# A change to a kernel

A Trainium2 kernel in Tile for eight cores. Each change is traced through the code before it is run; then its result is given, and at the end why.

## The inputs

From the reference program:

~~~python
kernel_name = 'mk_adj_resnorm_d2_adj_r2_7364a3'
~~~

The reference program's inputs, by name, type and shape, before any split over the cores:

~~~text
x: bfloat16 [16, 512, 512]
adj: bfloat16 [16, 512, 512]
L0_gnn_Wq: bfloat16 [512, 512]
L0_gnn_Wk: bfloat16 [512, 512]
L0_gnn_Wv: bfloat16 [512, 512]
L0_gnn_Wo: bfloat16 [512, 512]
L1_gnn_router_w: bfloat16 [512, 4]
L1_gnn_router_b: bfloat16 [4]
L1_gnn_expert_w: bfloat16 [4, 512, 512]
L1_gnn_bn_gamma: bfloat16 [4, 512]
L1_gnn_bn_beta: bfloat16 [4, 512]
~~~

## The kernel

This version passes the check below.

~~~python
import concourse.bass as bass
import concourse.replica_groups as rg
from concourse import mybir
from concourse.libnrt import PhysicalAddress
from concourse.masks import make_identity
AF = mybir.ActivationFunctionType
ALU = mybir.AluOpType
AX = mybir.AxisListType
F32 = mybir.dt.float32
BF = mybir.dt.bfloat16
I32 = mybir.dt.int32
ENG = mybir.EngineType
NB = 2
D = 512
C = 4
H = 16
SCALE = 512 ** -0.5
EPS = 1e-5
ALL = ("core_a", "core_b", "hbm")
def input_shard_spec():
    return {"x": (ALL, None, None), "adj": (ALL, None, None)}
def _phys(logical):
    return PhysicalAddress.from_phys(rg.logical_to_physical_core_id(logical, 0))
def _mask(a, b):
    return rg.get_dma_mask_from_physical(a.phys, b.phys)
def kernel(tc, ins, outs):
    nc = tc.nc
    out = outs[0]
    x, adj = ins["x"], ins["adj"]
    PS = bass.MemoryType.PSUM
    from contextlib import ExitStack
    with ExitStack() as st:
        const = st.enter_context(tc.tile_pool(name="const", bufs=1))
        big = st.enter_context(tc.tile_pool(name="big", bufs=1))
        work = st.enter_context(tc.tile_pool(name="work", bufs=6))
        small = st.enter_context(tc.tile_pool(name="small", bufs=8))
        psS = st.enter_context(tc.tile_pool(name="psS", bufs=3, space=PS))
        psO = st.enter_context(tc.tile_pool(name="psO", bufs=1, space=PS))
        psM = st.enter_context(tc.tile_pool(name="psM", bufs=1, space=PS))
        nc.scalar.preload_act_table_set("natural_log_exp_and_others")
        def nat(ap):
            return ap.rearrange("(c p) d -> p c d", p=128)
        xn = [big.tile([128, C, D], BF, name=f"xn{b}") for b in range(NB)]
        an = [big.tile([128, C, D], BF, name=f"an{b}", tag=f"an{b}") for b in range(NB)]
        wn = {k: big.tile([128, C, D], BF, name=f"wn_{k}", tag=f"wn_{k}") for k in "qkvo"}
        Wd = {k: nat(ins["L0_gnn_W" + k][:, :]) for k in "qkvo"}
        nc.sync.dma_start(out=xn[0][:], in_=nat(x[0]))
        for k in "qk":
            nc.sync.dma_start(out=wn[k][:], in_=Wd[k])
        nc.sync.dma_start(out=an[0][:], in_=nat(adj[0]))
        nc.sync.dma_start(out=wn["v"][:], in_=Wd["v"])
        nc.sync.dma_start(out=xn[1][:], in_=nat(x[1]))
        nc.sync.dma_start(out=an[1][:], in_=nat(adj[1]))
        nc.sync.dma_start(out=wn["o"][:], in_=Wd["o"])
        rw = const.tile([128, C, 4], BF, name="rw")
        rb = const.tile([128, 4], BF, name="rb")
        gb = const.tile([8, D], BF, name="gb")
        nc.gpsimd.dma_start(out=rw[:], in_=ins["L1_gnn_router_w"].rearrange("(c p) e -> p c e", p=128))
        nc.gpsimd.dma_start(
            out=rb[:], in_=ins["L1_gnn_router_b"].rearrange("(o e) -> o e", o=1).broadcast_to([128, 4]))
        nc.gpsimd.dma_start(out=gb[0:4, :], in_=ins["L1_gnn_bn_gamma"][:, :])
        nc.gpsimd.dma_start(out=gb[4:8, :], in_=ins["L1_gnn_bn_beta"][:, :])
        ident = const.tile([128, 128], BF, name="ident")
        make_identity(nc, ident[:])
        ones = const.tile([128, 32], BF, name="ones")
        nc.vector.memset(ones[:], 1.0)
        iota = const.tile([128, 4], F32, name="iota")
        for e in range(4):
            nc.vector.memset(iota[:, e:e + 1], float(e))
        WT = {k: const.tile([128, C, D], BF, name=f"WT_{k}") for k in "qkvo"}
        gbT = const.tile([128, C, 8], F32, name="gbT")
        xT = [big.tile([128, C, D], BF, name=f"xT{b}", tag=f"xT{b}") for b in range(NB)]
        aT = [big.tile([128, C, D], BF, name=f"aT{b}") for b in range(NB)]
        E = [big.tile([128, C, D], BF, name=f"E{b}") for b in range(NB)]
        QT = [big.tile([128, C, D], BF, name=f"QT{b}", tag=f"QT{b}") for b in range(NB)]
        KT = [big.tile([128, C, D], BF, name=f"KT{b}", tag=f"KT{b}") for b in range(NB)]
        V = [big.tile([128, C, D], BF, name=f"V{b}", tag=f"V{b}") for b in range(NB)]
        oT = [big.tile([128, C, D], BF, name=f"oT{b}") for b in range(NB)]
        x1 = [big.tile([128, C, D], BF, name=f"x1_{b}", tag=f"V{b}") for b in range(NB)]
        YT = [big.tile([128, C, D], BF, name=f"YT{b}", tag=f"xT{b}") for b in range(NB)]
        gT = [big.tile([128, C, D], BF, name=f"gT{b}", tag=f"an{b}") for b in range(NB)]
        We = [big.tile([128, C, D], BF, name=f"We{b}", tag="wn_" + "qk"[b]) for b in range(NB)]
        NST = 32
        stat = const.tile([128, NST], F32, name="stat")
        nc.vector.memset(stat[:], 0.0)
        oneh = [const.tile([128, 4], F32, name=f"oneh{b}") for b in range(NB)]
        eps = const.tile([128, 1], F32, name="eps")
        nc.vector.memset(eps[:], EPS)
        ones_f = const.tile([128, 128], F32, name="ones_f")
        nc.vector.memset(ones_f[:], 1.0)
        mode = ["S"]
        rot = [0]
        def bank(shape, dt, name):
            rot[0] += 1
            if mode[0] == "S" and rot[0] % 4:
                return psS.tile(shape, dt, name=name, tag="S")
            return psM.tile(shape, dt, name=name, tag="mm")
        def copy(eng, out, in_):
            if eng == "a":
                nc.scalar.copy(out=out, in_=in_)
            else:
                nc.vector.tensor_copy(out=out, in_=in_)
        def t_x(b, kc, eng="v"):
            tp = bank([128, D], BF, "tp")
            for c in range(C):
                nc.tensor.transpose(tp[:, c * 128:(c + 1) * 128], xn[b][:, c, kc * 128:(kc + 1) * 128], ident[:])
            copy(eng, xT[b][:, kc, :], tp[:])
        def t_adj(b, kc):
            tp = bank([128, D], BF, "tp")
            for c in range(C):
                nc.tensor.transpose(tp[:, c * 128:(c + 1) * 128], an[b][:, c, kc * 128:(kc + 1) * 128], ident[:])
            nc.scalar.activation(E[b][:, kc, :], tp[:], AF.Exp, scale=2.0)
            nc.vector.tensor_copy(out=aT[b][:, kc, :], in_=tp[:])
        def t_w(k, c, eng="v"):
            tp = bank([128, C, 128], BF, "tp")
            for kc in range(C):
                nc.tensor.transpose(tp[:, kc, :], wn[k][:, c, kc * 128:(kc + 1) * 128], ident[:])
            copy(eng, WT[k][:, :, c * 128:(c + 1) * 128], tp[:])
        def p_T(dst, w, b, g, eng="v"):
            ps = bank([128, D], F32, "pj")
            for kc in range(C):
                nc.tensor.matmul(ps[:], WT[w][:, kc, g * 128:(g + 1) * 128], xT[b][:, kc, :],
                                 start=kc == 0, stop=kc == C - 1)
            copy(eng, dst[:, g, :], ps[:])
        def p_V(b, mc):
            ps = bank([128, D], F32, "pj")
            for kc in range(C):
                nc.tensor.matmul(ps[:], xT[b][:, kc, mc * 128:(mc + 1) * 128], WT["v"][:, kc, :],
                                 start=kc == 0, stop=kc == C - 1)
            copy("v", V[b][:, mc, :], ps[:])
        cnt = [0]
        S_of, P_of = {}, {}
        def emit_S(u):
            b, g, mc = u
            S_of[u] = [psS.tile([128, 2, D], F32, name="S", tag="S") for _ in range(2)]
            for j in range(4):
                nc.tensor.matmul(S_of[u][j // 2][:, j % 2, :], KT[b][32 * j:32 * j + 32, g, mc * 128:(mc + 1) * 128],
                                 QT[b][32 * j:32 * j + 32, g, :], start=True, stop=True, tile_position=(32 * j, 0))
        def emit_exp(u):
            b, g, mc = u
            P = work.tile([128, C, D], BF, name="P", bufs=7)
            P_of[u] = P
            for hf in range(2):
                es = work.tile([128, 2, D], BF, name="es", bufs=3)
                nc.scalar.activation(es[:], S_of[u][hf][:], AF.Exp, scale=SCALE)
                ebc = E[b][:, mc, :].rearrange("p (o n) -> p o n", o=1).broadcast_to([128, 2, D])
                cnt[0] += 1
                eng = nc.gpsimd if cnt[0] % 3 == 0 else nc.vector
                eng.tensor_tensor(out=P[:, 2 * hf:2 * hf + 2, :], in0=es[:], in1=ebc, op=ALU.mult)
            del S_of[u]
        NH = D // 2
        def emit_PV(b, g, nh):
            os_ps = psO.tile([128, 2, NH], F32, name="os_ps")
            n0 = nh * NH
            for mc in range(C):
                for j in range(4):
                    h = 4 * g + j
                    nc.tensor.matmul(os_ps[32 * j:32 * j + 32, 0, :], V[b][:, mc, h * 32:(h + 1) * 32],
                                     P_of[(b, g, mc)][:, j, n0:n0 + NH],
                                     start=mc == 0, stop=False, tile_position=(0, 32 * j), skip_group_check=True)
                for j in range(4):
                    nc.tensor.matmul(os_ps[32 * j:32 * j + 32, 1, :], ones[:], P_of[(b, g, mc)][:, j, n0:n0 + NH],
                                     start=False, stop=mc == C - 1, tile_position=(0, 32 * j), skip_group_check=True)
            ln = work.tile([128, NH], F32, name="ln", bufs=2)
            nc.scalar.activation(ln[:], os_ps[:, 1, :], AF.Ln)
            nc.scalar.activation(ln[:], ln[:], AF.Exp, scale=-1.0)
            nc.vector.tensor_tensor(out=oT[b][:, g, n0:n0 + NH], in0=os_ps[:, 0, :], in1=ln[:], op=ALU.mult)
        def ln_from(ps, dst, eng="v"):
            s6 = small.tile([128, 6], F32, name="s6")
            nc.vector.bn_stats(out=s6[:], in_=ps[:])
            mv = small.tile([128, 2], F32, name="mv")
            nc.vector.bn_aggr(out=mv[:], in_=s6[:])
            r = small.tile([128, 2], F32, name="rs")
            nc.scalar.activation(r[:, 0:1], mv[:, 1:2], AF.Ln, bias=eps[:])
            nc.scalar.activation(r[:, 0:1], r[:, 0:1], AF.Exp, scale=-0.5)
            nc.vector.scalar_tensor_tensor(out=r[:, 1:2], in0=mv[:, 0:1], scalar=-1.0, in1=r[:, 0:1],
                                           op0=ALU.mult, op1=ALU.mult)
            if eng == "a":
                nc.scalar.activation(dst, ps[:], AF.Identity, scale=r[:, 0:1], bias=r[:, 1:2])
            else:
                nc.vector.tensor_scalar(out=dst, in0=ps[:], scalar1=r[:, 0:1], scalar2=r[:, 1:2],
                                        op0=ALU.mult, op1=ALU.add)
        def oproj(b, c):
            ps = bank([128, D], F32, "z")
            nc.tensor.matmul(ps[:], ident[:], xn[b][:, c, :], start=True, stop=False)
            for g in range(C):
                nc.tensor.matmul(ps[:], oT[b][:, g, c * 128:(c + 1) * 128], WT["o"][:, g, :],
                                 start=False, stop=g == C - 1)
            ln_from(ps, x1[b][:, c, :])
        def router(b):
            xm_ps = bank([128, C], F32, "xm_ps")
            for kc in range(C):
                for c in range(C):
                    nc.tensor.matmul(xm_ps[:, kc:kc + 1], x1[b][:, c, kc * 128:(kc + 1) * 128], ones[:, 0:1],
                                     start=c == 0, stop=c == C - 1)
            xm = small.tile([128, C], F32, name="xm")
            nc.vector.tensor_scalar(out=xm[:], in0=xm_ps[:], scalar1=1.0 / 512, scalar2=None, op0=ALU.mult)
            xr = small.tile([128, C, 4], F32, name="xr", bufs=2)
            nc.vector.tensor_tensor(out=xr[:], in0=rw[:],
                                    in1=xm[:].rearrange("p (c o) -> p c o", o=1).broadcast_to([128, C, 4]),
                                    op=ALU.mult)
            xs = small.tile([128, 4], F32, name="xs")
            nc.vector.tensor_reduce(out=xs[:], in_=xr[:].rearrange("p c e -> p e c"), axis=AX.X, op=ALU.add)
            return xs
        def router2(b, xs):
            sc_ps = bank([128, 4], F32, "sc_ps")
            nc.tensor.matmul(sc_ps[:], ones_f[:], xs[:], start=True, stop=True)
            sc = small.tile([128, 4], F32, name="sc")
            nc.vector.tensor_tensor(out=sc[:], in0=sc_ps[:], in1=rb[:], op=ALU.add)
            mx = small.tile([128, 1], F32, name="mx")
            nc.vector.tensor_reduce(out=mx[:], in_=sc[:], axis=AX.X, op=ALU.max)
            lt = small.tile([128, 4], F32, name="lt")
            nc.vector.tensor_scalar(out=lt[:], in0=sc[:], scalar1=mx[:], scalar2=100.0, op0=ALU.is_lt, op1=ALU.mult)
            nc.vector.tensor_tensor(out=lt[:], in0=lt[:], in1=iota[:], op=ALU.add)
            idx = stat[:, 16 + b:17 + b]
            nc.vector.tensor_reduce(out=idx, in_=lt[:], axis=AX.X, op=ALU.min)
            nc.vector.tensor_scalar(out=oneh[b][:], in0=iota[:], scalar1=idx, scalar2=None, op0=ALU.is_equal)
            ii = small.tile([1, 1], I32, name="ii")
            nc.vector.tensor_copy(out=ii[:], in_=stat[0:1, 16 + b:17 + b])
            rv = nc.sync.value_load(ii[0:1, 0:1], min_val=0, max_val=3)
            src = ins["L1_gnn_expert_w"].rearrange("e (c p) k -> p e c k", p=128)
            nc.sync.dma_start(out=We[b][:], in_=src[:, bass.ds(rv, 1), :, :].rearrange("p o c k -> p (o c) k"))
        def y_mm(b, kc):
            ps = bank([128, D], F32, "y")
            for c in range(C):
                nc.tensor.matmul(ps[:], x1[b][:, c, kc * 128:(kc + 1) * 128], aT[b][:, c, :],
                                 start=c == 0, stop=c == C - 1)
            nc.scalar.copy(out=YT[b][:, kc, :], in_=ps[:])
        def yw(b, k):
            ps = bank([128, D], F32, "yw")
            for dc in range(C):
                nc.tensor.matmul(ps[:], We[b][:, dc, k * 128:(k + 1) * 128], YT[b][:, dc, :],
                                 start=dc == 0, stop=dc == C - 1)
            s6 = small.tile([128, 6], F32, name="s6")
            nc.vector.bn_stats(out=s6[:], in_=ps[:])
            mv = small.tile([128, 2], F32, name="mv")
            nc.vector.bn_aggr(out=mv[:], in_=s6[:])
            o = b * 8 + k
            nc.vector.tensor_copy(out=stat[:, o:o + 1], in_=mv[:, 0:1])
            nc.vector.scalar_tensor_tensor(out=stat[:, o + 4:o + 5], in0=mv[:, 0:1], scalar=mv[:, 0:1],
                                           in1=mv[:, 1:2], op0=ALU.mult, op1=ALU.add)
            nc.scalar.copy(out=gT[b][:, k, :], in_=ps[:])
        def t_gb():
            tpg = bank([128, C, 8], BF, "tpg")
            for kc in range(C):
                nc.tensor.transpose(tpg[:, kc, :], gb[:, kc * 128:(kc + 1) * 128], ident[0:8, 0:8])
            nc.vector.tensor_copy(out=gbT[:], in_=tpg[:])
        jobs = []
        def job(key, cost, fn, *a):
            jobs.append((key, cost, fn, a))
        def QK(b, g, w=True):
            for k, dst in (("q", QT), ("k", KT)):
                if w:
                    job(("qk", b, g), 0.27, t_w, k, g)
            for k, dst in (("q", QT), ("k", KT)):
                job(("qk", b, g), 1.06, p_T, dst[b], k, b, g)
        for kc in range(C):
            job(("E", 0), 0.27, t_adj, 0, kc)
        for c in range(C):
            job(("V", 0), 0.27, t_w, "v", c)
        for mc in range(C):
            job(("V", 0), 1.06, p_V, 0, mc)
        for g in range(1, C):
            QK(0, g)
        for kc in range(C):
            job(("xT", 1), 0.27, t_x, 1, kc)
        QK(1, 0, False)
        for kc in range(C):
            job(("E", 1), 0.27, t_adj, 1, kc)
        for mc in range(C):
            job(("V", 1), 1.06, p_V, 1, mc)
        for g in range(1, C):
            QK(1, g, False)
        for c in range(C):
            job(("wo",), 0.27, t_w, "o", c)
        job(("gb",), 0.1, t_gb)
        for c in range(C):
            job(("o", 0), 1.3, oproj, 0, c)
        xs_of = {}
        def r1(b):
            xs_of[b] = router(b)
        def r2(b):
            router2(b, xs_of[b])
        job(("r", 0), 0.6, r1, 0)
        job(("y", 0), 1.06, y_mm, 0, 0)
        job(("r", 0), 0.1, r2, 0)
        for kc in range(1, C):
            job(("y", 0), 1.06, y_mm, 0, kc)
        for k in range(C):
            job(("yw", 0), 1.06, yw, 0, k)
        def pour(budget=None, upto=None):
            while jobs:
                if upto is not None:
                    if not any(k == upto for k, *_ in jobs):
                        return budget
                elif budget <= 0:
                    return budget
                _, cost, fn, a = jobs.pop(0)
                fn(*a)
                if budget is not None:
                    budget -= cost
            return budget
        units = [(b, g, mc) for b in range(NB) for g in range(C) for mc in range(C)]
        with tc.manual_schedule(engines={ENG.PE}):
            for kc in range(C):
                t_x(0, kc, "av"[kc % 2])
            for k in "qk":
                t_w(k, 0, "a" if k == "q" else "v")
            p_T(QT[0], "q", 0, 0, "a")
            p_T(KT[0], "k", 0, 0, "v")
            pour(upto=("E", 0))
            mode[0] = "M"
            emit_S(units[0])
            emit_exp(units[0])
            pv = []
            credit = 0.0
            for i, u in enumerate(units):
                b, g, mc = u
                if i + 1 < len(units):
                    nb, ng, nmc = units[i + 1]
                    pour(upto=("qk", nb, ng))
                    pour(upto=("E", nb))
                    emit_S(units[i + 1])
                    emit_exp(units[i + 1])
                if i + 3 < len(units):
                    pour(upto=("qk",) + units[i + 3][:2])
                if b == 0 or g < C - 1 or mc < C - 1:
                    credit = pour(min(credit, 0) + 0.95)
                if pv:
                    pour(upto=("V", pv[0][0]))
                    emit_PV(*pv.pop(0))
                if mc == C - 1:
                    pv += [(b, g, 0), (b, g, 1)]
            mode[0] = "S"
            while pv:
                emit_PV(*pv.pop(0))
                credit = pour(1.0)
            b = 1
            for c in range(C):
                oproj(b, c)
                pour(1.0)
            pour(upto=("yw", 0))
            xs = router(b)
            y_mm(b, 0)
            router2(b, xs)
            for kc in range(1, C):
                y_mm(b, kc)
            for k in range(C):
                yw(b, k)
        groups = [list(range(8))]
        every = const.tile([128, 8, NST], F32, name="every")
        with tc.collective(replica_groups=groups, shared_outs=[every[:]], sems=1) as cc:
            inc = cc.remote_dma_broadcast_einops(every[:], stat[:], remote_sem=cc.sems[0],
                                                 repeat="R p f -> S p R f")
            cc.wait_inc(cc.sems[0], inc, acquire=[every[:]])
        ab = [small.tile([128, 2, C], F32, name=f"ab{b}") for b in range(NB)]
        for b in range(NB):
            ga = small.tile([128, C, 4], F32, name="ga")
            gsel = small.tile([128, 2, C], F32, name="gsel")
            ohb = oneh[b][:].rearrange("p (o e) -> p o e", o=1).broadcast_to([128, C, 4])
            for t in range(2):
                nc.vector.tensor_tensor(out=ga[:], in0=gbT[:, :, 4 * t:4 * t + 4], in1=ohb, op=ALU.mult)
                nc.vector.tensor_reduce(out=gsel[:, t, :], in_=ga[:], axis=AX.X, op=ALU.add)
            w = small.tile([128, 8, 2], F32, name="w")
            nc.vector.tensor_scalar(out=w[:], in0=every[:, :, 16:18], scalar1=stat[:, 16 + b:17 + b], scalar2=None,
                                    op0=ALU.is_equal)
            wc = small.tile([128, 1], F32, name="wc")
            nc.vector.tensor_reduce(out=wc[:], in_=w[:], axis=AX.XY, op=ALU.add)
            nc.vector.tensor_scalar(out=wc[:], in0=wc[:], scalar1=1.0, scalar2=None, op0=ALU.max)
            nc.vector.reciprocal(out=wc[:], in_=wc[:])
            pr = small.tile([128, 8, 2, 8], F32, name="pr", bufs=1)
            nc.vector.tensor_tensor(
                out=pr[:], in0=every[:, :, 0:16].rearrange("p r (b k) -> p r b k", b=2),
                in1=w[:].rearrange("p r (b o) -> p r b o", o=1).broadcast_to([128, 8, 2, 8]), op=ALU.mult)
            sm = small.tile([128, 8], F32, name="sm")
            nc.vector.tensor_reduce(out=sm[:], in_=pr[:].rearrange("p r b k -> p k (r b)"), axis=AX.X, op=ALU.add)
            nc.vector.tensor_scalar(out=sm[:], in0=sm[:], scalar1=wc[:], scalar2=None, op0=ALU.mult)
            va = small.tile([128, C], F32, name="va")
            nc.vector.tensor_tensor(out=va[:], in0=sm[:, 0:4], in1=sm[:, 0:4], op=ALU.mult)
            nc.vector.tensor_tensor(out=va[:], in0=sm[:, 4:8], in1=va[:], op=ALU.subtract)
            nc.scalar.activation(va[:], va[:], AF.Ln, bias=eps[:])
            nc.scalar.activation(va[:], va[:], AF.Exp, scale=-0.5)
            nc.vector.tensor_tensor(out=ab[b][:, 0, :], in0=va[:], in1=gsel[:, 0, :], op=ALU.mult)
            nc.vector.tensor_tensor(out=va[:], in0=sm[:, 0:4], in1=ab[b][:, 0, :], op=ALU.mult)
            nc.vector.tensor_tensor(out=ab[b][:, 1, :], in0=gsel[:, 1, :], in1=va[:], op=ALU.subtract)
        NCH = 8
        fint = [big.tile([128, C, D], BF, name=f"fin{b}", tag=f"KT{b}") for b in range(NB)]
        fin = [fint[i // C][:, i % C, :] for i in range(NCH)]
        recv = [big.tile([128, 7, D], BF, name=f"recv{i}") for i in range(NCH)]
        for b in range(NB):
            yT = big.tile([128, C, D], BF, name="yT", tag=f"QT{b}")
            for k in range(C):
                nc.scalar.activation(yT[:, k, :], gT[b][:, k, :], AF.Relu,
                                     scale=ab[b][:, 0, k:k + 1], bias=ab[b][:, 1, k:k + 1])
            for c in range(C):
                ps = bank([128, D], F32, "z2")
                for k in range(C):
                    nc.tensor.matmul(ps[:, k * 128:(k + 1) * 128], yT[:, k, c * 128:(c + 1) * 128], ident[:],
                                     start=k == 0, stop=False)
                nc.tensor.matmul(ps[:], ident[:], x1[b][:, c, :], start=False, stop=True)
                ln_from(ps, fin[b * C + c])
        def orow(rank, i):
            b, c = divmod(i, C)
            return out[2 * rank + b, c * 128:(c + 1) * 128, :]
        with tc.collective(replica_groups=groups, shared_outs=[r[:] for r in recv], sems=NCH) as cc:
            for arm in tc.SwitchCoreId([ENG.Pool, ENG.SP, ENG.Activation], n=128):
                r = arm.logical % 8
                root = arm.logical - r
                dst = _phys(root)
                if r == 0:
                    cc.wait_entry_barrier(synchronizes=[])
                    for i in range(NCH):
                        nc.sync.dma_start(out=orow(0, i), in_=fin[i])
                    n_inc = sum(_mask(_phys(root + s), dst).bit_count() for s in range(1, 8))
                    for i in range(NCH):
                        cc.wait_inc(cc.sems[i], n_inc, acquire=[recv[i][:]])
                        for s in range(1, 8):
                            (nc.sync if s % 2 else nc.scalar).dma_start(out=orow(s, i), in_=recv[i][:, s - 1, :])
                else:
                    for i in range(NCH):
                        cc.remote_dma(recv[i][:, r - 1, :], fin[i], remote_sem=cc.sems[i], pid=dst.pnc,
                                      routing_id=dst.rid, dma_engine_mask=_mask(arm.pa, dst))
~~~

## The check

Each version is built for the chip and then run in the instruction-level simulator with its race detector on. The run must end, and the outputs must be finite and agree with the reference within bounds. A version can fail by a data race, a semaphore race, a deadlock, NaN or inf, wrong values, a read of memory that it has not written, or a refusal by the build. The simulator fills memory that was never written with NaN and refuses most reads of bytes that still belong to an earlier tile. Tile gives a tile its slot at its first write; tiles of one tag take their slots in the order in which the code first writes them, while other ready work may be reordered; a deadlock over slots is found when the kernel is built.

## Change 1, to the kernel above

~~~diff
--- before.py
+++ after.py
@@ -35,8 +35,7 @@
         work = st.enter_context(tc.tile_pool(name="work", bufs=6))
         small = st.enter_context(tc.tile_pool(name="small", bufs=8))
         psS = st.enter_context(tc.tile_pool(name="psS", bufs=3, space=PS))
-        psO = st.enter_context(tc.tile_pool(name="psO", bufs=1, space=PS))
-        psM = st.enter_context(tc.tile_pool(name="psM", bufs=1, space=PS))
+        psM = st.enter_context(tc.tile_pool(name="psM", bufs=2, space=PS))
         nc.scalar.preload_act_table_set("natural_log_exp_and_others")
         def nat(ap):
             return ap.rearrange("(c p) d -> p c d", p=128)
@@ -71,12 +70,16 @@
         gbT = const.tile([128, C, 8], F32, name="gbT")
         xT = [big.tile([128, C, D], BF, name=f"xT{b}", tag=f"xT{b}") for b in range(NB)]
         aT = [big.tile([128, C, D], BF, name=f"aT{b}") for b in range(NB)]
-        E = [big.tile([128, C, D], BF, name=f"E{b}") for b in range(NB)]
+        E = [big.tile([128, C, D], BF, name=f"E{b}", tag=f"E{b}") for b in range(NB)]
         QT = [big.tile([128, C, D], BF, name=f"QT{b}", tag=f"QT{b}") for b in range(NB)]
         KT = [big.tile([128, C, D], BF, name=f"KT{b}", tag=f"KT{b}") for b in range(NB)]
-        V = [big.tile([128, C, D], BF, name=f"V{b}", tag=f"V{b}") for b in range(NB)]
+        V = [big.tile([128, C, H, 33], BF, name=f"V{b}") for b in range(NB)]
+        on = [big.tile([128, C, D], BF, name=f"on{b}", tag="wn_" + "vo"[b]) for b in range(NB)]
+        rall = [const.tile([128, C, C, 4], F32, name=f"rall{b}") for b in range(NB)]
+        for b in range(NB):
+            nc.gpsimd.memset(V[b][:, :, :, 32:33], 1.0)
         oT = [big.tile([128, C, D], BF, name=f"oT{b}") for b in range(NB)]
-        x1 = [big.tile([128, C, D], BF, name=f"x1_{b}", tag=f"V{b}") for b in range(NB)]
+        x1 = [big.tile([128, C, D], BF, name=f"x1_{b}", tag=f"QT{b}") for b in range(NB)]
         YT = [big.tile([128, C, D], BF, name=f"YT{b}", tag=f"xT{b}") for b in range(NB)]
         gT = [big.tile([128, C, D], BF, name=f"gT{b}", tag=f"an{b}") for b in range(NB)]
         We = [big.tile([128, C, D], BF, name=f"We{b}", tag="wn_" + "qk"[b]) for b in range(NB)]
@@ -109,8 +112,8 @@
             tp = bank([128, D], BF, "tp")
             for c in range(C):
                 nc.tensor.transpose(tp[:, c * 128:(c + 1) * 128], an[b][:, c, kc * 128:(kc + 1) * 128], ident[:])
-            nc.scalar.activation(E[b][:, kc, :], tp[:], AF.Exp, scale=2.0)
             nc.vector.tensor_copy(out=aT[b][:, kc, :], in_=tp[:])
+            nc.scalar.activation(E[b][:, kc, :], aT[b][:, kc, :], AF.Exp, scale=2.0)
         def t_w(k, c, eng="v"):
             tp = bank([128, C, 128], BF, "tp")
             for kc in range(C):
@@ -127,7 +130,7 @@
             for kc in range(C):
                 nc.tensor.matmul(ps[:], xT[b][:, kc, mc * 128:(mc + 1) * 128], WT["v"][:, kc, :],
                                  start=kc == 0, stop=kc == C - 1)
-            copy("v", V[b][:, mc, :], ps[:])
+            copy("v", V[b][:, mc, :, 0:32], ps[:].rearrange("p (h d) -> p h d", d=32))
         cnt = [0]
         S_of, P_of = {}, {}
         def emit_S(u):
@@ -138,33 +141,35 @@
                                  QT[b][32 * j:32 * j + 32, g, :], start=True, stop=True, tile_position=(32 * j, 0))
         def emit_exp(u):
             b, g, mc = u
-            P = work.tile([128, C, D], BF, name="P", bufs=7)
+            P = work.tile([128, C, D], BF, name="P", bufs=6)
             P_of[u] = P
             for hf in range(2):
                 es = work.tile([128, 2, D], BF, name="es", bufs=3)
                 nc.scalar.activation(es[:], S_of[u][hf][:], AF.Exp, scale=SCALE)
                 ebc = E[b][:, mc, :].rearrange("p (o n) -> p o n", o=1).broadcast_to([128, 2, D])
                 cnt[0] += 1
-                eng = nc.gpsimd if cnt[0] % 3 == 0 else nc.vector
+                eng = nc.gpsimd if cnt[0] % 8 in (2, 5, 7) else nc.vector
                 eng.tensor_tensor(out=P[:, 2 * hf:2 * hf + 2, :], in0=es[:], in1=ebc, op=ALU.mult)
             del S_of[u]
-        NH = D // 2
-        def emit_PV(b, g, nh):
-            os_ps = psO.tile([128, 2, NH], F32, name="os_ps")
-            n0 = nh * NH
-            for mc in range(C):
+        def emit_PV(b, g, np_):
+            os_ps = psM.tile([128, 2, 4, 33], F32, name="os_ps", tag="mm")
+            for i in range(2):
                 for j in range(4):
-                    h = 4 * g + j
-                    nc.tensor.matmul(os_ps[32 * j:32 * j + 32, 0, :], V[b][:, mc, h * 32:(h + 1) * 32],
-                                     P_of[(b, g, mc)][:, j, n0:n0 + NH],
-                                     start=mc == 0, stop=False, tile_position=(0, 32 * j), skip_group_check=True)
-                for j in range(4):
-                    nc.tensor.matmul(os_ps[32 * j:32 * j + 32, 1, :], ones[:], P_of[(b, g, mc)][:, j, n0:n0 + NH],
-                                     start=False, stop=mc == C - 1, tile_position=(0, 32 * j), skip_group_check=True)
-            ln = work.tile([128, NH], F32, name="ln", bufs=2)
-            nc.scalar.activation(ln[:], os_ps[:, 1, :], AF.Ln)
-            nc.scalar.activation(ln[:], ln[:], AF.Exp, scale=-1.0)
-            nc.vector.tensor_tensor(out=oT[b][:, g, n0:n0 + NH], in0=os_ps[:, 0, :], in1=ln[:], op=ALU.mult)
+                    n0 = (2 * np_ + i) * 128
+                    for mc in range(C):
+                        nc.tensor.matmul(os_ps[:, i, j, :], P_of[(b, g, mc)][:, j, n0:n0 + 128],
+                                         V[b][:, mc, 4 * g + j, :], start=mc == 0, stop=mc == C - 1)
+            r = rall[b][:, g, 2 * np_:2 * np_ + 2, :]
+            nc.vector.reciprocal(out=r, in_=os_ps[:, :, :, 32])
+            nc.vector.tensor_tensor(
+                out=on[b][:, 2 * np_:2 * np_ + 2, g * 128:(g + 1) * 128].rearrange("p c (h d) -> p c h d", d=32),
+                in0=os_ps[:, :, :, 0:32],
+                in1=r.rearrange("p c (h o) -> p c h o", o=1).broadcast_to([128, 2, 4, 32]), op=ALU.mult)
+        def t_o(b, g):
+            tp = bank([128, D], BF, "tp")
+            for c in range(C):
+                nc.tensor.transpose(tp[:, c * 128:(c + 1) * 128], on[b][:, c, g * 128:(g + 1) * 128], ident[:])
+            copy("v", oT[b][:, g, :], tp[:])
         def ln_from(ps, dst, eng="v"):
             s6 = small.tile([128, 6], F32, name="s6")
             nc.vector.bn_stats(out=s6[:], in_=ps[:])
@@ -329,13 +334,17 @@
                 if pv:
                     pour(upto=("V", pv[0][0]))
                     emit_PV(*pv.pop(0))
+                    if len(pv) == 0:
+                        jobs.insert(0, (("t", pb, pg), 0.27, t_o, (pb, pg)))
                 if mc == C - 1:
                     pv += [(b, g, 0), (b, g, 1)]
+                    pb, pg = b, g
             mode[0] = "S"
             while pv:
                 emit_PV(*pv.pop(0))
                 credit = pour(1.0)
             b = 1
+            t_o(1, C - 1)
             for c in range(C):
                 oproj(b, c)
                 pour(1.0)
@@ -388,7 +397,7 @@
         fin = [fint[i // C][:, i % C, :] for i in range(NCH)]
         recv = [big.tile([128, 7, D], BF, name=f"recv{i}") for i in range(NCH)]
         for b in range(NB):
-            yT = big.tile([128, C, D], BF, name="yT", tag=f"QT{b}")
+            yT = big.tile([128, C, D], BF, name="yT", tag=f"E{b}")
             for k in range(C):
                 nc.scalar.activation(yT[:, k, :], gT[b][:, k, :], AF.Relu,
                                      scale=ab[b][:, 0, k:k + 1], bias=ab[b][:, 1, k:k + 1])
~~~

### Trace

1. Hunks in order.
 - Pools: `psO` goes; `psM` becomes `bufs=2`.
 - Tiles: E gets tag `E{b}`; V becomes [128,4,16,33] with its own tag and a GpSimd memset of column 32; `on` is new, on tags `wn_v` and `wn_o`; `rall` is new in `const`; x1 moves from tag V to `QT{b}`.
 - `t_adj`: E is computed from aT instead of PSUM.
 - `p_V`: copies into columns 0:32 of each head.
 - `emit_exp`: P has 6 buffers instead of 7; GpSimd's share is 3 in 8.
 - `emit_PV`: output is now [n, 33] per head, in tag "mm"; reciprocal and multiply write `on`; new `t_o` transposes `on` into oT.
 - Loop: a `t_o` job is put at the front of `jobs` when `pv` empties; `t_o(1, C - 1)` follows the loop.
 - yT moves from tag QT to E.

2. PSUM count. S tiles are 2·512·4 = 4096 bytes, two banks, times 3 = 6 banks. "mm" holds at most 2048 bytes; os_ps is 2·4·33·4 = 1056 bytes. Two slots are 2 banks, so the total is 8 of 8. SBUF falls: P loses 4096 bytes and ln 2048, against 256 for V and 512 for rall. Space closes.

3. New matmul. Does the repeated `start=mc == 0` in one bank damage earlier results? Stationary P is [128,128], moving V is [128,33], output is [128,33]. The four mc trips run inside each (i, j), so a group is finished before the next start. The Trainium skill's PSUM page says that `first_mm` clears bits and not data, over the bank and the quadrants written. Finished columns keep their sums. The line `for mc in range(C)` as innermost loop closes this. The last n0 is 3·128 = 384, ending at 512, in bounds.

4. V's column 32 is written by `nc.gpsimd.memset(V[b][:, :, :, 32:33], 1.0)` in SBUF, and columns 0:32 by `copy("v", ...)`, so all 33 are written before the PV matmuls. The reciprocal takes one PSUM input; the multiply takes one PSUM and one SBUF input. GpSimd touches only SBUF. The operands are legal.

5. P with 6 slots. At i = 4g+5 the code emits exp for unit 4g+6 before `emit_PV(b, g, 1)`, so units 4g to 4g+6 are seven live tiles. Does this lock? The multiply into P(4g+6) waits for P(4g), released by PV(g,1) on PE. PE's work between, `emit_S` and the poured jobs, needs S slots freed by the exps and mm slots freed by copies, none of which needs P(4g+6). Only PE has a manual order; the other ready work can pass. It is a stall and not a cycle.

6. Tag reuse.
 - on[0] on `wn_v`: its first write is in PV(0,0,0) at i=4; the four `t_w("v")` jobs are popped at i=0. Closed.
 - x1[0] on QT0: written by `oproj(0, c)`, after the wo jobs; the last QT0 read is `emit_S` for unit 15, at i=14. Needs the schedule below.
 - on[1] on `wn_o`: the first write is in PV(1,0,0); the readers of `wn["o"]` are the `("wo",)` jobs. Which comes first on PE? The budget has to be run.

7. Running `pour(min(credit, 0) + 0.95)`, after E0 has gone in the prologue:
 - i=0: four t_w v; credit −0.13.
 - i=1: `units[4]` forces the four p_V and all of QK(0,1), uncharged. Then 0.82 pays for two t_w and one p_T of QK(0,2); −0.78.
 - i=2: p_T; −0.89. i=3: one t_w; −0.21. i=4: t_w, p_T; −0.59.
 - i=5: p_T; −0.70; PV(0,0,1), then t_o(0,0) is inserted.
 - i=6: t_o; −0.02. i=7: four t_x; −0.15. i=8: p_T of QK(1,0); −0.26. i=9: p_T; −0.37; t_o(0,1) inserted.
 - i=10: t_o and two t_adj; −0.23. i=11: two t_adj and p_V(1,0); −0.88. i=12: p_V; −0.99. i=13: budget −0.04, nothing; t_o(0,2) inserted.
 - i=14: t_o, p_V; −0.42. i=15: p_V; −0.53. i=16: p_T of QK(1,1); −0.64.
 - i=17: `units[20]` forces the other p_T of (1,1); then one of (1,2); −0.75; t_o(0,3) inserted.
 - i=18: t_o; −0.07. i=19: p_T of (1,2); −0.18.
 - i=20: p_T of QK(1,3); −0.29. Then PV(1,0,0): on[1]'s first write.
 - i=21: last p_T of QK(1,3); −0.40. PV(1,0,1), then t_o(1,0) goes to the front.
 - i=22: 0.55 pays for t_o(1,0), leaving 0.28, and only then for t_w("o",0) and t_w("o",1).

8. So the `wn["o"]` reads come after on[1]'s first write and after `t_o(1, 0)`. No forced pour pulls them forward: none names `("wo",)`, and `pour(upto=("V", 1))` stops at V1. QT0's reads at i=14 precede oproj(0), which closes the x1 question.

9. What does the order mean? `on[1]` and `wn["o"]` share tag `wn_o` in `big`, `bufs=1`. The slot is released only after every accessor of `wn["o"]`, including all four t_w("o"). The multiply writing on[1] waits for that release. `t_o(1, 0)` on PE reads `on[b][:, c, ...]`, so it waits for the multiply. PE is under `tc.manual_schedule(engines={ENG.PE})`, where t_w("o",0) stands behind t_o(1,0). The cycle is: on[1] write → release of wn["o"] → t_w("o") → t_o(1,0) → on[1] write.

10. Could free mm slots break it? No. The two os_ps of group (1,0) also hold both mm slots, since their only remaining reader is the blocked multiply, so even without the data dependency `bank` in mode "M" would have no slot. Could DVE reordering break it? No, since the blocking order is PE's. The margin is large: after i=20, one p_T and four t_w still stand before the wo reads are complete.

11. Remaining places. yT on `E{b}` is written after the last exp multiply of that batch. `t_o(1,2)`, inserted at i=29, is popped at i=30 or in the post-loop pour, before oproj(1). rall is written by the reciprocal before its read. These show no earlier fault.

12. Forecast: the fault is the cycle through tag `wn_o`, fixed by the Python job order and PE's manual order, so it does not depend on timing. It should be found when the kernel is built, as a deadlock over slots, before any value can be compared.

Verdict before the run: it deadlocks (chance of passing: 3 in 100).

### Result

The version deadlocked.

~~~text
concourse.bass_interp.DeadlockException: Deadlock detected!
Tile on1_166 (needed by I-1129, InstTensorTensor from kernel.py::164) is waiting for a slot of tag 'wn_o' of pool 'big' (bufs=1); all of that tag's slots are held by wn_o_120.
If the tiles on a line above must be live at the same time, raise bufs= for their tag or give some of them another tag.
Core 0, ins I-1198, InstMatmult from kernel.py::171 deadlocked waiting for instruction I-1129, InstTensorTensor from kernel.py::164 to complete in instruction I-1198
Core 0, ins I-1199, InstMatmult from kernel.py::171 deadlocked waiting for instruction I-1129, InstTensorTensor from kernel.py::164 to complete in instruction I-1199
Core 0, ins I-1199, InstMatmult from kernel.py::171 deadlocked waiting for instruction I-1198, InstMatmult from kernel.py::171 to start in instruction I-1199
Core 0, ins I-1200, InstMatmult from kernel.py::171 deadlocked waiting for instruction I-1199, InstMatmult from kernel.py::171 to start in instruction I-1200
Core 0, ins I-1201, InstMatmult from kernel.py::171 deadlocked waiting for instruction I-1200, I
~~~

## Trying a fix

Steps 8 and 9 found this fault: `on1_166`, needed by the multiply I-1129, waits for the one slot of `wn_o`, held by `wn_o_120`, while the `t_o` transposes I-1198 to I-1200 wait ahead of its readers. The repair gives `on[1]` its own tag; `on[0]` may stay on `wn_v`.

~~~diff
--- before.py
+++ after.py
@@ -75,5 +75,5 @@
         KT = [big.tile([128, C, D], BF, name=f"KT{b}", tag=f"KT{b}") for b in range(NB)]
         V = [big.tile([128, C, H, 33], BF, name=f"V{b}") for b in range(NB)]
-        on = [big.tile([128, C, D], BF, name=f"on{b}", tag="wn_" + "vo"[b]) for b in range(NB)]
+        on = [big.tile([128, C, D], BF, name=f"on{b}", tag=("wn_v", "on1")[b]) for b in range(NB)]
         rall = [const.tile([128, C, C, 4], F32, name=f"rall{b}") for b in range(NB)]
         for b in range(NB):
~~~

The first write of `on[1]` no longer waits for any reader of `wn["o"]`, so the cycle is gone. The new tag costs 4096 bytes per partition. The change had freed 6144 and added 768, so the total stays 1280 below the kernel that passed. The six P slots release in PE order, and the other shared tags have finished readers before their next write. The remaining risk is a value or race fault that the deadlock hid. Chance of passing: 88 in 100.

The patched version passed the check.

The run confirms that with `on[1]` off `wn_o` the build completes and the values agree; the patched version was not run on a chip. The patch cures the fault. It gives up only the sharing of that slot, 4096 bytes per partition; `on[0]` still reuses `wn_v`. Emitting the four `t_w` "o" jobs before `emit_PV(1, 0, 0)` would be another place to mend.

## Why change 1 failed

A one-slot tag passes to its next tile only after the old tile's last access, and an engine in manual order cannot bring that access forward. The first half shows in the message, the second in `tc.manual_schedule(engines={ENG.PE})`. In the kernel before the change, `wn["o"]` was alone on its tag, so its late transposes held up no other tile.

On a chip. The build stops while the instructions are being ordered, so no program exists and nothing reaches a chip.

The trace in hindsight. The forecast was right. Step 9 decided it, resting on the order counted in steps 7 and 8. The recount gives the same credits: −0.13 after i=0, −0.99 after i=12, −0.29 at i=20, −0.40 at i=21, and 0.28 left after `t_o(1, 0)` at i=22. The patched version keeps `bufs=6` for P, both `mm` slots and the new QT and E tags, so the doubts closed in steps 2, 5, 6 and 11 stay closed under the check.

To carry over. When a new tile is put on the one-slot tag of an older tile, and an engine runs in code order, list the older tile's last readers and check that they are emitted on that engine before any instruction that waits for the new tile's first write. Where a budgeted job queue sets that order, count it through, bind it with a forced pour, or give the new tile its own tag if the space allows.
